# Group-normalised Newton-Schulz matrix square root and spectral convolution with residual adds

A Trainium2 kernel in Tile, and a series of changes to it. Each change is traced through the code, then its result is given.

The main loop steps up to nine `newton` generators, one per group of four channels, round by round; `yield from rest` yields twice, so successive parts of a group lie two rounds apart. Images with `0 < b < FIRST` are far groups, which transpose `v` through DRAM and start about every `FAR` = 3 rounds, later where no lane is free; the others transpose `v` on TensorE and start about every `NEAR` = 5. `four` places the working tiles in `sets` or, for the early groups, by turns in `early`, which `change` later closes to make room for `modes` and `inv`. All PSUM results use one tag `ps` with eight banks, and finished groups pass through `settle`, `forward`, `spectrum`, the weight products and `inverse`. Tile derives the semaphores, `kept` holds chosen instructions in program order, and slots of one tag are handed out in the order of first writes.

## The reference

~~~python
import numpy as np
import jax
import jax.numpy as jnp
def _softmax(x, axis=-1):
    return jax.nn.softmax(x, axis=axis)
def _gelu(x):
    return jax.nn.gelu(x, approximate=True)
def _silu(x):
    return jax.nn.silu(x)
def _sigmoid(x):
    return jax.nn.sigmoid(x)
def _layernorm(x, axis=-1, eps=1e-5):
    m = jnp.mean(x, axis=axis, keepdims=True)
    v = jnp.var(x, axis=axis, keepdims=True)
    return (x - m) / jnp.sqrt(v + eps)
def _scatter_add(tgt, idx, src, axis=0):
    return tgt.at[idx].add(src)
def _segment_sum(src, seg, n):
    return jax.ops.segment_sum(src, seg, n)
kernel_name = 'mk_conv_preact_d2_conv_nchw32_f4a4f8'
def setup_inputs(seed: int = 0):
    np.random.seed(seed)
    _w = jnp.asarray
    def _rec_inputs():
        import jax
        import jax.numpy as jnp
        _gk = jax.random.key(seed)
        x = 0.007807 + 0.1251 * jax.random.normal(jax.random.fold_in(_gk, 1), (32, 32, 128, 128), jnp.float32)
        return x
    x = _rec_inputs()
    def _L0_conv_setup():
        import jax, jax.numpy as jnp
        import numpy as np
        NUM_ITER = 5
        B_S, C, N_C = (32, 32, 128)
        key = jax.random.key(seed)
        X = jax.random.normal(key, (B_S, C, N_C, N_C), dtype=jnp.float32)
        A = jnp.einsum('bcij,bckj->bcik', X, X) / N_C
        A = A + 0.001 * jnp.eye(N_C, dtype=jnp.float32)
        return {'A': A}
    _L0_conv_all = _L0_conv_setup()
    _L0_conv_in = {k: v for k, v in _L0_conv_all.items() if k in ()}
    del _L0_conv_all
    def _L1_conv_setup():
        import jax, jax.numpy as jnp
        import numpy as np
        M1 = 32
        M2 = 32
        key = jax.random.key(seed)
        k1, k2, k3 = jax.random.split(key, 3)
        in_ch, out_ch = (32, 32)
        scale = 1.0 / (in_ch * out_ch)
        x = jax.random.normal(k1, (8, in_ch, 256, 256), dtype=jnp.float32)
        weights1 = scale * jax.random.uniform(k2, (in_ch, out_ch, M1, M2), dtype=jnp.float32)
        weights2 = scale * jax.random.uniform(k3, (in_ch, out_ch, M1, M2), dtype=jnp.float32)
        return {'x': x, 'weights1': weights1, 'weights2': weights2}
    _L1_conv_all = _L1_conv_setup()
    _L1_conv_in = {k: v for k, v in _L1_conv_all.items() if k in ('weights1', 'weights2', )}
    del _L1_conv_all
    return {
        "x": x,
        "L1_conv_weights1": _L1_conv_in["weights1"],
        "L1_conv_weights2": _L1_conv_in["weights2"],
    }
def reference(x, L1_conv_weights1, L1_conv_weights2):
    import jax
    import jax.numpy as jnp
    def _L0_conv_ref(A):
        import jax, jax.numpy as jnp
        import numpy as np
        NUM_ITER = 5
        B_S, C, N_C = (32, 32, 128)
        b_s, c, n_c, _ = A.shape
        A2 = A.reshape(b_s * c, n_c, n_c)
        normA = jnp.sqrt(jnp.sum(A2 * A2, axis=(1, 2)))
        Y = A2 / normA[:, None, None]
        I = jnp.eye(n_c, dtype=A.dtype)[None]
        Z = jnp.broadcast_to(I, A2.shape)
        for _ in range(NUM_ITER):
            T = 0.5 * (3.0 * I - jnp.matmul(Z, Y))
            Y = jnp.matmul(Y, T)
            Z = jnp.matmul(T, Z)
        sA = Y * jnp.sqrt(normA)[:, None, None]
        return sA.reshape(b_s, c, n_c, n_c)
    def _L1_conv_ref(x, weights1, weights2):
        import jax, jax.numpy as jnp
        import numpy as np
        M1 = 32
        M2 = 32
        B, Ci, H, W = x.shape
        Co = weights1.shape[1]
        x_dht = jnp.fft.fftn(x.astype(jnp.complex64), axes=(2, 3)).real
        top = jnp.einsum('bixy,ioxy->boxy', x_dht[:, :, :M1, :M2], weights1)
        bot = jnp.einsum('bixy,ioxy->boxy', x_dht[:, :, -M1:, :M2], weights2)
        out_dht = jnp.zeros((B, Co, H, W), dtype=x.dtype)
        out_dht = out_dht.at[:, :, :M1, :M2].set(top)
        out_dht = out_dht.at[:, :, -M1:, :M2].set(bot)
        y = jnp.fft.ifftn(out_dht.astype(jnp.complex64), axes=(2, 3)).real
        return y
    def _gn(v, G=16, eps=1e-5):
        B_, C_, H_, W_ = v.shape
        g = v.reshape(B_, G, C_ // G, H_, W_)
        m = jnp.mean(g, axis=(2, 3, 4), keepdims=True)
        s = jnp.var(g, axis=(2, 3, 4), keepdims=True)
        return ((g - m) / jnp.sqrt(s + eps)).reshape(v.shape)
    def _ln_c(v, eps=1e-6):
        m = jnp.mean(v, axis=1, keepdims=True)
        s = jnp.var(v, axis=1, keepdims=True)
        return (v - m) / jnp.sqrt(s + eps)
    def _ln_t(v, eps=1e-5):
        m = jnp.mean(v, axis=-1, keepdims=True)
        s = jnp.var(v, axis=-1, keepdims=True)
        return (v - m) / jnp.sqrt(s + eps)
    def _to_tokens(v):
        B_, C_, H_, W_ = v.shape
        return v.reshape(B_, C_, H_ * W_).transpose(0, 2, 1)
    def _from_tokens(t, like):
        B_, C_, H_, W_ = like.shape
        return t.transpose(0, 2, 1).reshape(B_, C_, H_, W_)
    x = x + _L0_conv_ref(_gn(x))
    x = x + _L1_conv_ref(_gn(x), L1_conv_weights1, L1_conv_weights2)
    return x
~~~

## The kernel

This version passes the check below.

~~~python
from contextlib import ExitStack
import concourse.bass as bass
import concourse.tile as tile
from concourse import mybir
from concourse.masks import make_identity
from concourse._compat import with_exitstack
F32 = mybir.dt.float32
AF = mybir.ActivationFunctionType
ALU = mybir.AluOpType
AX = mybir.AxisListType
PSUM = bass.MemoryType.PSUM
DRAM = bass.MemoryType.DRAM
P = 128
B = 32
C = 32
G = 16
LANES, LESS = 9, 5
FAR, NEAR = 27 / 9, 25 / 5
GROUPS = (21, 8, 3)
QA = 3 + 12 ** (1 / 3)
QR = 2 * QA - 9
QD = 39 / QA
EYE = 36 / 16
QS = EYE / QD
MS = -QA * QS
FIRST = GROUPS[0] - 1
MORE = FIRST * 8 + 6
NB = 8
EPS = 1e-5
K = 64
KK = 16
L = 32
T_FW = slice(0, 64)
T_FH = slice(64, 192)
T_IH = slice(192, 320)
T_IW = slice(320, 576)
T_COLS = 576
@with_exitstack
def conv_preact_kernel(
    ctx: ExitStack,
    tc: tile.TileContext,
    x: bass.AP,
    xt_in: bass.AP,
    wk: bass.AP,
    table: bass.AP,
    out: bass.AP,
):
    nc = tc.nc
    const = ctx.enter_context(tc.tile_pool(name="const", bufs=1))
    dram = ctx.enter_context(tc.tile_pool(name="dram", bufs=1, space=DRAM))
    tab = const.tile([P, T_COLS], F32, name="tab")
    nc.sync.dma_start(out=tab, in_=table)
    ident = const.tile([P, P], F32, name="ident")
    make_identity(nc, ident)
    eye1 = const.tile([P, 1, P], F32, name="eye")
    nc.vector.tensor_scalar_mul(eye1[:, 0, :], ident, EYE)
    eye = eye1.to_broadcast([P, 4, P])
    avg_mean = const.tile([P, P], F32, name="avg_mean")
    nc.vector.memset(avg_mean, -1.0 / 512)
    avg_v = const.tile([P, 1], F32, name="avg_v")
    nc.vector.memset(avg_v, 0.5 / (P * P))
    avg_0 = const.tile([P, 1], F32, name="avg_0")
    nc.vector.memset(avg_0, -P * P / 256)
    mid = [dram.tile([P, C, P], F32, name=f"mid{b}", tag=f"mid{b}") for b in range(B)]
    xs, od = [], []
    for i, n in enumerate(GROUPS):
        few = n <= NB
        shape = [KK // 2, P, n, 64] if few else [KK, P, B, 32]
        xs.append(dram.tile(shape, F32, name=f"xs{i}", tag=f"xs{i}"))
        shape = [KK, 4, 32, 8 * C] if few else [KK, 4, B, L * C]
        od.append(dram.tile(shape, F32, name=f"od{i}", tag=f"od{i}"))
    where = [(i, b) for i, n in enumerate(GROUPS) for b in range(n)]
    stp = ctx.enter_context(tc.tile_pool(name="stp", bufs=4))
    up = ctx.enter_context(tc.tile_pool(name="up", bufs=1))
    sp = ctx.enter_context(tc.tile_pool(name="sp", bufs=1))
    small = ctx.enter_context(tc.tile_pool(name="small", bufs=1))
    phase = ctx.enter_context(ExitStack())
    sets = phase.enter_context(tc.tile_pool(name="sets", bufs=1))
    ps8 = ctx.enter_context(tc.tile_pool(name="ps8", bufs=8, space=PSUM))
    first = ExitStack()
    early = first.enter_context(tc.tile_pool(name="early", bufs=1, side="right"))
    modes = inv = None
    diags, plain = [], []
    def change():
        nonlocal modes, inv, early
        first.close()
        early = None
        modes = ctx.enter_context(tc.tile_pool(name="modes", bufs=1, side="right"))
        inv = ctx.enter_context(tc.tile_pool(name="inv", bufs=1, side="right"))
        for i in range(2):
            diags.append(modes.tile([P, 2048], F32, name=f"diag{i}"))
            plain.append(modes.tile([P, 1024], F32, name=f"plain{i}"))
    tail = False
    def page(name):
        return modes.tile([P, 1024], F32, tag="page", name=name, bufs=3)
    def bank():
        return ps8.tile([P, 4, P], F32, tag="ps", name="ps")
    def root(v, n, tag, f=1.0):
        s0 = small.tile([P, n], F32, tag=f"{tag}_s0", name=f"{tag}_s0")
        nc.scalar.activation(s0, v, AF.Sqrt, scale=1.0 / (f * f))
        q = small.tile([P, n], F32, tag=f"{tag}_q", name=f"{tag}_q")
        nc.vector.reciprocal(q, s0)
        nc.vector.tensor_mul(q, q, v)
        nc.vector.scalar_tensor_tensor(q, q, 1.0 / (f * f), s0, ALU.mult, ALU.add)
        s = small.tile([P, n], F32, tag=f"{tag}_s", name=f"{tag}_s", bufs=3)
        nc.vector.tensor_scalar_mul(s, q, 0.5 * f)
        return s
    def moments(st, tag):
        per = st.shape[1] // G
        f = st.rearrange("p (g c) (e t) -> p g (c e) t", c=per, t=3)
        ms = small.tile([P, G], F32, tag=f"{tag}_ms", name=f"{tag}_ms")
        nc.vector.tensor_reduce(ms, f[:, :, :, 1], AX.X, ALU.add)
        yield
        pm = bank()[:, 0, 0:G]
        nc.tensor.matmul(pm, avg_mean, ms, start=True, stop=True)
        nm = small.tile([P, G], F32, tag=f"{tag}_nm", name=f"{tag}_nm", bufs=2)
        nc.vector.tensor_scalar_mul(nm, pm, 2 / per)
        d = small.tile([P, G, 2 * per], F32, tag=f"{tag}_d", name=f"{tag}_d")
        nc.vector.tensor_tensor(
            d, f[:, :, :, 1], nm[:, :, None].to_broadcast([P, G, 2 * per]), ALU.add
        )
        nc.vector.tensor_mul(d, d, d)
        nc.vector.scalar_tensor_tensor(d, d, 128.0 / per, f[:, :, :, 2], ALU.mult, ALU.add)
        return ms, nm, d
    kept = tc.keep_in_program_order
    def prep(b, made):
        st = small.tile([P, C, 6], F32, tag="a_st", name=f"a_st{b}", bufs=2)
        tiles = []
        def load(i):
            t = stp.tile([P, 4, P], F32, tag="xs", name=f"xs{b}_{i}")
            kept(nc.scalar.dma_start(out=t, in_=xt_in[b, :, 4 * i : 4 * i + 4, :]))
            tiles.append(t)
        for i in range(3):
            load(i)
        yield
        for i in range(C // 4):
            for c in range(4):
                nc.vector.bn_stats(st[:, 4 * i + c, :], tiles[i][:, c, :])
            yield
            if i + 3 < C // 4:
                load(i + 3)
        _, nm, d = yield from moments(st, "a")
        q = small.tile([P, C], F32, tag="a_qs", name=f"a_qs{b}")
        nc.vector.tensor_reduce(
            q, d.rearrange("p g (c e) -> p (g c) e", e=2), AX.X, ALU.add
        )
        yield
        pq = bank()[:, 0, 0:C]
        nc.tensor.matmul(pq, avg_mean, q, start=True, stop=True)
        v = small.tile([P, C + G], F32, tag="a_v", name=f"a_v{b}")
        nc.vector.tensor_scalar_mul(v[:, 0:C], pq, -512 / (P * P))
        yield
        vg = small.tile([P, G], F32, tag="a_vg", name=f"a_vg{b}")
        nc.vector.tensor_reduce(
            vg, v[:, 0:C].rearrange("p (g c) -> p g c", c=2), AX.X, ALU.add
        )
        nc.vector.tensor_scalar(v[:, C:], vg, 0.5, EPS, ALU.mult, ALU.add)
        s = root(v, C + G, "a_r")
        iv = small.tile([P, C + G], F32, tag="a_inv", name=f"a_inv{b}")
        nc.vector.reciprocal(iv, s)
        yield
        sc = small.tile([P, C], F32, tag="a_sc", name=f"a_sc{b}", bufs=2)
        nc.vector.tensor_scalar_mul(sc, iv[:, 0:C], MS / P)
        n = small.tile([P, G, 2], F32, tag="a_n", name=f"a_n{b}")
        nc.vector.tensor_tensor(
            n,
            s[:, 0:C].rearrange("p (g c) -> p g c", c=2),
            iv[:, C:, None].to_broadcast([P, G, 2]),
            ALU.mult,
        )
        nn = small.tile([P, C], F32, tag="a_nn", name=f"a_nn{b}")
        nc.vector.tensor_scalar_mul(
            nn, n.rearrange("p g c -> p (g c)"), P * (1.5 / EYE) ** 2
        )
        sn = root(nn, C, "a_t")
        scr = small.tile([P, C], F32, tag="a_scr", name=f"a_scr{b}", bufs=2)
        nc.vector.tensor_scalar_mul(scr, sc, QR * QS / MS)
        off = small.tile([P, G, 2], F32, tag="a_off", name=f"a_off{b}", bufs=2)
        nc.vector.tensor_tensor(
            off,
            scr.rearrange("p (g c) -> p g c", c=2),
            nm[:, :, None].to_broadcast([P, G, 2]),
            ALU.mult,
        )
        off = off.rearrange("p g c -> p (g c)")
        offm = small.tile([P, C], F32, tag="a_offm", name=f"a_offm{b}", bufs=2)
        nc.vector.tensor_scalar_mul(offm, off, MS / (QR * QS))
        made[b] = (nm, sc, offm, sn, scr, off)
        yield
    rooms = dict(b=(4, 2), xt=(10, 4), x=(3, 2), r=(5, 2), v=(3, 3), w=(3, 2), q=(4, 2), y=(4, 2))
    rooms.update(m=(4, 2), mb=(2, 1), t=(3, 2), y4=(2, 2), turn=(0, 4))
    turns = dict.fromkeys(rooms, 0)
    def four(tag, more):
        n, m = rooms[tag]
        if more:
            turns[tag] += 1
            if turns[tag] % (n + m) >= n:
                return early.tile([P, 4, P], F32, tag=tag + "_early", name=tag, bufs=m)
        return sets.tile([P, 4, P], F32, tag=tag, name=tag, bufs=n)
    def taken(ps, tag, more, f=1.0):
        t = four(tag, more)
        if f == 1.0:
            nc.scalar.copy(t, ps)
        else:
            nc.scalar.mul(t, ps, f)
        return t
    def plus(ps, f, t, tag, more):
        s = four(tag, more)
        nc.vector.scalar_tensor_tensor(s, ps, f, t, ALU.mult, ALU.add)
        return s
    def blocks(t):
        return t.rearrange("p c x -> p (c x)").rearrange("p (a c j) -> p a c j", a=4, c=4)
    def plus_eye(mb, far, more):
        r = four("r", more)
        if far:
            nc.gpsimd.tensor_tensor(
                blocks(r).rearrange("p a c j -> p c a j"),
                mb.rearrange("p c (a j) -> p c a j", a=4),
                eye.rearrange("p c (a j) -> p c a j", a=4),
                ALU.add,
            )
        else:
            nc.gpsimd.tensor_tensor(r, mb, eye, ALU.add)
        return r
    def products(lhsT, rhs):
        ps = bank()
        for j in range(4):
            nc.tensor.matmul(ps[:, j, :], lhsT[:, j], rhs[:, j], start=True, stop=True)
        return ps
    def transposed(t):
        ps = bank()
        for j in range(4):
            nc.tensor.transpose(ps[:, j, :], t[:, j, :], ident)
        return ps
    def is_far(b):
        return 0 < b < FIRST
    def has_more(b, g):
        return b * (C // 4) + g < MORE
    raw = {}
    def fetch(b, g):
        xt, t = four("xt", has_more(b, g)), four("b", has_more(b, g))
        kept(nc.scalar.dma_start(out=t, in_=x[b, :, 4 * g : 4 * g + 4, :]))
        kept(nc.scalar.dma_start(out=xt, in_=xt_in[b, :, 4 * g : 4 * g + 4, :]))
        raw[b, g] = xt, t
    norms = []
    def staged(b, g, nm, sc, offm, sn, scr, off):
        m = four("x", has_more(b, g))
        xt, mb = raw.pop((b, g))
        def on_scalar(t, x, offset, scale, c):
            c = slice(c, c + 1)
            kept(
                nc.scalar.activation(t, x, AF.Identity, bias=offset[:, c], scale=scale[:, c])
            )
        for j in range(4):
            c = 4 * g + j
            if j < 2 or not is_far(b):
                kept(
                    nc.gpsimd.tensor_scalar(
                        m[:, j, :],
                        xt[:, j, :],
                        nm[:, c // 2 : c // 2 + 1],
                        sc[:, c : c + 1],
                        ALU.add,
                        ALU.mult,
                    )
                )
            else:
                on_scalar(m[:, j, :], xt[:, j, :], offm, sc, c)
            on_scalar(mb[:, j, :], mb[:, j, :], off, scr, c)
            yield
        ready.append((xt, m, mb, plus_eye(mb, is_far(b), has_more(b, g))))
        yield
    def quartic(m, mb, r, far, more, wide):
        v = plus(products(mb, m), -1 / (QA * QR * QS), m, "v", more)
        if far:
            t = four("turn", more)
            form = "p c (b i) -> p b c i" if wide else "p c (i b) -> p b c i"
            nc.vector.transpose(blocks(t), v.rearrange(form, b=4))
            held = dram.tile([P, 512], F32, name="turn", tag="turn", bufs=8)
            kept(nc.sync.dma_start(out=held, in_=t.rearrange("p c x -> p (c x)")))
            yield from rest
            w = four("w", more)
            wb = blocks(w).rearrange("p a c j -> p a (c j)")
            if wide:
                for b in range(4):
                    rows = slice(32 * b, 32 * b + 32)
                    src = held[:, P * b : P * b + P].rearrange("(a i) x -> i a x", a=4)
                    kept(nc.sync.dma_start(out=wb[rows], in_=src))
            else:
                src = held.rearrange("(a i) (b x) -> (i b) a x", a=4, b=4)
                kept(nc.sync.dma_start(out=wb, in_=src))
            yield from rest
            nc.gpsimd.tensor_tensor(w, w, r, ALU.add)
            w = blocks(w).rearrange("p a c j -> p c a j")
        else:
            yield from rest
            w = plus(transposed(v), 1.0, r, "w", more)
        yield from rest
        q = plus(products(v, w), 1 / (16 * QS * QS), eye, "q", more)
        yield from rest
        return q
    rest = (None, None)
    def newton(g, sn, xt, m, mb, r, far, more):
        q = yield from quartic(m, mb, r, far, more, False)
        y = taken(products(q, m), "y", more, 1 / MS)
        yield from rest
        m = taken(products(q, y), "m", more, MS)
        yield from rest
        mb = taken(transposed(m), "mb", more, QR * QS / MS)
        r = plus_eye(mb, far, more)
        yield from rest
        q = yield from quartic(m, mb, r, far, more, True)
        pw, py = products(q, m), products(q, y)
        w, y = taken(pw, "t", more, 1 / MS), four("y4", more)
        for j in range(4):
            c = 4 * g + j
            nc.scalar.mul(y[:, j, :], py[:, j, :], sn[:, c : c + 1])
        yield from rest
        t = plus(products(w, q), -0.5 * EYE / 1.5, eye, "t", more)
        yield from rest
        nc.vector.tensor_tensor(xt, products(t, y), xt, ALU.add)
        yield
    folds = {}
    settled = []
    def settle(b, g, st, xt):
        kept(nc.sync.dma_start(out=mid[b][:, 4 * g : 4 * g + 4, :], in_=xt))
        if g % 2 == 0:
            folds[b, g // 2] = sets.tile([P, 8, P], F32, tag="fold", name=f"fold{b}_{g}", bufs=3)
        f = folds[b, g // 2][:, 4 * (g % 2) : 4 * (g % 2) + 4, :]
        for half, op in enumerate((ALU.add, ALU.subtract)):
            nc.gpsimd.tensor_tensor(
                f[:, :, 64 * half : 64 * half + 64], xt[:, :, 0:64], xt[:, :, 64:128], op
            )
        for j in range(2):
            nc.vector.bn_stats(
                st[:, 2 * g + j, :], xt[:, 2 * j : 2 * j + 2, :].rearrange("p c h -> p (c h)")
            )
        settled.append((b, g))
        yield
    def forward(b, q, u):
        fs = [folds.pop((b, 2 * q + i)) for i in range(2)]
        ps = bank()
        out = ps.rearrange("p j x -> p (j x)").rearrange("p (c h) -> p c h", h=64)
        cos, sin = (slice(T_FW.start + 32 * i, T_FW.start + 32 * i + 32) for i in range(2))
        for i in (1, 0):
            rows = slice(64 * i + 32, 64 * i + 64)
            kept(
                nc.tensor.matmul(
                    out[rows, :, 1:64], tab[:, sin], fs[i][:, :, 65:128], start=True, stop=True
                )
            )
            rows = slice(64 * i, 64 * i + 32)
            kept(
                nc.tensor.matmul(out[rows], tab[:, cos], fs[i][:, :, 0:64], start=True, stop=True)
            )
        for i in (1, 0):
            rows = slice(64 * i + 32, 64 * i + 64)
            kept(
                nc.tensor.matmul(
                    out[rows, :, 0], tab[:, cos], fs[i][:, :, 64], start=True, stop=True
                )
            )
        sw = sp.tile([P, 4, P], F32, tag="sp", name="sw", bufs=2)
        nc.scalar.copy(sw, ps)
        yield
        ps = transposed(sw)
        for i in range(2):
            c = 8 * q + 4 * i
            nc.scalar.copy(
                u[:, :, :, c : c + 4].rearrange("h s l c -> h (s l) c"),
                ps[:, :, 64 * i : 64 * i + 64].rearrange("h c m -> h m c"),
            )
        yield
    def spectrum(b, u, st):
        uv = u.rearrange("h s (t e l) c -> h s e t (l c)", e=2, l=4)
        ps = [bank() for _ in range(2)]
        for s in range(2):
            for i in range(2):
                for e in range(2):
                    rows = slice(64 * i, 64 * i + 64)
                    nc.tensor.matmul(
                        ps[i][64 * e : 64 * e + 64, 0:2, :],
                        tab[rows, T_FH.start + s * K : T_FH.start + (s + 1) * K],
                        uv[rows, s, e],
                        start=(s == 0),
                        stop=(s == 1),
                    )
        z = sp.tile([P, 4, P], F32, tag="sp", name="z", bufs=2)
        for i in range(2):
            nc.scalar.copy(
                z.rearrange("p t (l i c) -> p (t l) i c", i=2, c=G)[:, :, i, :],
                ps[i].rearrange("p a x -> p (a x)")[:, 0:256].rearrange("p (m c) -> p m c", c=G),
            )
        yield
        ms, _, d = yield from moments(st, "b")
        yield
        q = small.tile([P, G], F32, tag="b_qs", name=f"b_qs{b}")
        nc.vector.tensor_reduce(q, d, AX.X, ALU.add)
        qr = small.tile([P, 8, G], F32, tag="b_qr", name=f"b_qr{b}")
        nc.vector.tensor_copy(qr, q[:, None, :].to_broadcast([P, 8, G]))
        mr = small.tile([P, 2, G], F32, tag="b_mr", name=f"b_mr{b}")
        nc.vector.tensor_copy(mr, ms[:, None, :].to_broadcast([P, 2, G]))
        yield
        pv = bank()[:, 0, :]
        nc.tensor.matmul(
            pv[:, 0:1], qr.rearrange("p l g -> p (l g)"), avg_v, start=True, stop=True
        )
        nc.tensor.matmul(
            pv[0:C, 1:2], mr.rearrange("p c g -> p (c g)"), avg_0, start=True, stop=True
        )
        v = small.tile([P, 2], F32, tag="b_v", name=f"b_v{b}")
        nc.vector.tensor_scalar(v[:, 0:1], pv[:, 0:1], 1.0, EPS, ALU.mult, ALU.add)
        nc.vector.tensor_copy(v[0:C, 1:2], pv[0:C, 1:2])
        yield
        s = root(v[:, 0:1], 1, "b_r", 256.0)
        r = small.tile([P, 1], F32, tag="b_inv", name=f"b_inv{b}")
        nc.vector.reciprocal(r, s)
        yield
        ps = transposed(z)
        spec = sp.tile([P, 4, P], F32, tag="sp", name=f"spec{b}", bufs=2)
        spec = spec.rearrange("p a x -> p (a x)").rearrange("p (k q t) -> p k q t", q=4, t=8)
        nc.scalar.activation(
            spec.rearrange("p k q t -> p t (k q)"),
            ps.rearrange("p t (e k) -> p (t e) k", e=2),
            AF.Identity,
            scale=r,
        )
        nc.vector.scalar_tensor_tensor(
            spec[0:C, 0, 0, 0:1], v[0:C, 1:2], r[0:C], spec[0:C, 0, 0, 0:1], ALU.mult, ALU.add
        )
        yield
        i, j = where[b]
        kept(
            nc.sync.dma_start(
                out=xs[i][:, :, j, :].rearrange("k p m -> p k m"),
                in_=spec.rearrange("p (k e) q t -> p k (e q t)", e=KK // xs[i].shape[0]),
            )
        )
        yield
    def wide_products(i):
        n = GROUPS[i]
        wts = [t.rearrange("p (l q t o) -> p l q t o", l=4, q=4, t=4) for t in diags]
        xks = [t.rearrange("p (b m) -> p b m", b=B) for t in plain]
        def load(step):
            kk, h = divmod(step, 2)
            for l4 in range(4):
                rows = slice(32 * l4, 32 * l4 + 32)
                kept(nc.sync.dma_start(out=wts[h][rows, l4], in_=wk[kk, rows, h]))
            if not h:
                kept(nc.sync.dma_start(out=xks[kk % 2][:, 0:n, :], in_=xs[i][kk, :, 0:n, :]))
        def store(kk, om):
            kept(
                nc.sync.dma_start(
                    out=od[i][kk].rearrange("q b x -> (q b) x"),
                    in_=om,
                )
            )
        for t in diags + plain:
            nc.gpsimd.memset(t, 0.0)
        load(0)
        load(1)
        done = None
        for step in range(2 * KK):
            yield
            kk, h = divmod(step, 2)
            wt, xk = wts[h], xks[kk % 2]
            if not h:
                om = page(f"om{i}_{kk}")
            pm = bank()
            for t in range(4):
                for q in range(4):
                    nc.tensor.matmul(
                        pm[32 * q : 32 * q + 32, t, :],
                        xk[:, :, 8 * q + 4 * h + t],
                        wt[:, :, q, t, :],
                        start=True,
                        stop=True,
                    )
            nc.scalar.copy(
                om.rearrange("p (o l) -> p o l", l=L)[:, :, 16 * h : 16 * h + 16],
                pm.rearrange("p t (l o) -> p o (t l)", l=4),
            )
            if done and not h:
                store(*done)
            if h:
                done = kk, om
            if step + 2 < 2 * KK:
                load(step + 2)
        store(*done)
        yield
    def small_products(i):
        n = GROUPS[i]
        parts = [slice(32 * q, 32 * q + 4 * n) for q in range(4)] if n < NB else [slice(0, P)]
        size = 4 * n * 64
        xks = [
            t[:, size * j : size * j + size].rearrange("p (b m) -> p b m", m=64)
            for t in diags
            for j in range(2048 // size)
        ]
        wts = [t.rearrange("p (e q t o) -> p e q t o", e=2, q=4, t=4) for t in plain] + late_wts
        def load_weights(kk):
            if kk < 2 or not late:
                kept(nc.sync.dma_start(out=wts[kk % len(wts)], in_=wk[kk]))
        def load_spectra(k2):
            for l4 in range(4):
                rows = slice(32 * l4, 32 * l4 + 32)
                kept(
                    nc.sync.dma_start(
                        out=xks[k2 % len(xks)][rows, n * l4 : n * l4 + n, :],
                        in_=xs[i][k2, rows, 0:n, :],
                    )
                )
        def store(k2, om):
            for rows in parts:
                kept(
                    nc.sync.dma_start(
                        out=od[i][2 * k2 : 2 * k2 + 2].rearrange("e q b x -> (q b) e x")[rows],
                        in_=om.rearrange("p (e x) -> p e x", e=2)[rows],
                    )
                )
        for t in diags:
            nc.gpsimd.memset(t, 0.0)
        for kk in range(2):
            load_weights(kk)
        for k2 in range(len(xks)):
            load_spectra(k2)
        done = None
        for kk in range(KK):
            yield
            k2, e = divmod(kk, 2)
            wt, xk = wts[kk % len(wts)], xks[k2 % len(xks)]
            if not e:
                pm = bank()
            for t in range(8):
                for q in range(4):
                    nc.tensor.matmul(
                        pm[32 * q : 32 * q + 4 * n, 2 * e + t // 4, 32 * (t % 4) : 32 * (t % 4) + 32],
                        xk[:, :, 32 * e + 8 * q + t],
                        wt[:, t // 4, q, t % 4, :],
                        start=True,
                        stop=True,
                    )
            if kk + len(wts) < KK:
                load_weights(kk + len(wts))
            if done and not e:
                store(*done)
            if e:
                om = page(f"om{i}_{k2}")[:, 0:512]
                for j, rows in enumerate(parts):
                    copy = nc.vector.tensor_copy if j % 2 else nc.scalar.copy
                    copy(om[rows], pm.rearrange("p a x -> p (a x)")[rows])
                done = k2, om
                if k2 + len(xks) < KK // 2:
                    load_spectra(k2 + len(xks))
        store(*done)
        yield
    obs = {}
    yts = {}
    def load_products(b):
        if b < B and b not in obs:
            g, n = where[b]
            few = GROUPS[g] <= NB
            ob = page(f"or{b}") if few else inv.tile([P, 1024], F32, tag="ob", name=f"ob{b}", bufs=2)
            if few:
                src, dst = od[g][:, :, n : 4 * GROUPS[g] : GROUPS[g], :].rearrange("k q l x -> (k q) l x"), "p (l x) -> p l x"
            else:
                src, dst = od[g][:, :, n, :].rearrange("k q x -> (k q) x"), "p (l x) -> p (l x)"
            for e in range(2):
                kept(nc.sync.dma_start(out=ob[64 * e : 64 * e + 64].rearrange(dst, l=4), in_=src))
            obs[b] = ob
    def load_input(b, e):
        if b >= B or (b, e) in yts:
            return
        yts[b, e] = []
        for i in range(2):
            o = 16 * e + 8 * i
            turn = len(yts) + i
            if late and turn % 2:
                y = late[0].tile([P, 8, P], F32, tag="yt_late", name=f"yt{b}_{o}", bufs=8)
            else:
                y = inv.tile([P, 8, P], F32, tag="yt", name=f"yt{b}_{o}", bufs=6)
            kept(nc.sync.dma_start(out=y, in_=mid[b][:, o : o + 8, :]))
            yts[b, e].append(y)
    stores = []
    def store():
        while stores:
            b, o, y = stores.pop(0)
            kept((nc.scalar if tail else nc.sync).dma_start(out=out[b, :, o : o + 8, :], in_=y))
    sums = []
    def unfold():
        while sums:
            b, o, y, d = sums.pop(0)
            engine = nc.vector if tail and o % 16 else nc.gpsimd
            for half, op in enumerate((ALU.subtract, ALU.add)):
                yh = y[:, :, 64 * half : 64 * half + 64]
                engine.tensor_tensor(yh, yh, d, op)
            stores.append((b, o, y))
    def inverse(b):
        more = where[b][1] < GROUPS[where[b][0]] - 1
        load_products(b)
        load_input(b, 0)
        yield
        ob = obs[b]
        if GROUPS[where[b][0]] <= NB:
            ob = inv.tile([P, 1024], F32, tag="ob", name=f"ob{b}", bufs=2)
            nc.scalar.copy(
                ob.rearrange("p (o t l) -> p o t l", t=8, l=4),
                obs[b].rearrange("p (l t o) -> p o t l", l=4, t=8),
            )
        ob = ob.rearrange("p (e j m) -> p e j m", e=2, j=4)
        if more:
            load_products(b + 1)
        pg = [bank() for _ in range(2)]
        for j in range(4):
            for e in range(2):
                rows = slice(64 * e, 64 * e + 64)
                nc.tensor.matmul(
                    pg[e][:, j, :], ob[rows, e, j, :], tab[rows, T_IH], start=True, stop=True
                )
        gts = []
        for e in range(2):
            gts.append(inv.tile([P, 4, P], F32, tag="gt", name=f"gt{b}_{e}", bufs=3))
            nc.scalar.copy(gts[e], pg[e])
        unfold()
        yield
        for e in range(2):
            store()
            py = [bank().rearrange("p j x -> p (j x)") for _ in range(4)]
            py = [p.rearrange("p (s c h) -> p s c h", s=2, h=64) for p in py]
            cos, sin = (slice(T_IW.start + P * i, T_IW.start + P * i + P) for i in range(2))
            for s, table, h, g in (
                (0, cos, slice(0, 64), slice(0, 64)),
                (1, sin, slice(1, 64), slice(65, 128)),
                (1, cos, slice(0, 1), slice(64, 65)),
            ):
                for i in range(4):
                    rows = slice(32 * i, 32 * i + 32)
                    nc.tensor.matmul(
                        py[i][:, s, :, h],
                        tab[rows, table],
                        gts[e][rows, :, g],
                        start=True,
                        stop=True,
                    )
            d = page(f"d{b}_{e}").rearrange("p (c h) -> p c h", h=64)
            for i in range(2):
                for j in range(2):
                    n = 2 * (1 - i) + j
                    nc.scalar.copy(d[:, 4 * n : 4 * n + 4, :], py[n][:, 1])
                for j in range(2):
                    y = yts[b, e][i][:, 4 * j : 4 * j + 4, :]
                    y = y.rearrange("p c (s h) -> p c s h", s=2)
                    half = py[2 * i + j][:, 0, :, None, :].to_broadcast([P, 4, 2, 64])
                    nc.vector.tensor_tensor(y, half, y, ALU.add)
                unfold()
                sums.append((b, 16 * e + 8 * i, yts[b, e][i], d[:, 8 * i : 8 * i + 8, :]))
                if not i:
                    yield
            if not e:
                load_input(b, 1)
            elif more:
                load_input(b + 1, 0)
            yield
        if not more:
            unfold()
            yield
            store()
    made = {}
    preps = []
    posts = []
    specs = []
    prods = []
    backs = []
    def step(queue):
        while queue and next(queue[0], queue) is queue:
            queue.pop(0)
    late = []
    late_wts = []
    lanes = [None] * LANES
    due = 0
    todo = [(b, g) for b in range(B) for g in range(C // 4)]
    fetches = list(todo)
    stages = list(todo)
    ready = []
    ended = {}
    def stage():
        b, g = stages.pop(0)
        if g == 0:
            while b not in made:
                step(preps)
            if b + 1 < B:
                preps.append(prep(b + 1, made))
        norms.append(staged(b, g, *made[b]))
        if fetches:
            fetch(*fetches.pop(0))
    def end(b, g, xt):
        if g == 0:
            u = up.tile([P, 2, L, G], F32, tag="u", name=f"u{b}")
            st = small.tile([P, G, 6], F32, tag="b_st", name=f"b_st{b}", bufs=2)
            ended[b] = (u, st)
        u, st = ended[b]
        posts.append(settle(b, g, st, xt))
        if g % 4 == 3:
            posts.append(forward(b, g // 4, u))
        if g == C // 4 - 1:
            posts.append(last(b, u, st))
    def last(b, u, st):
        specs.append(spectrum(b, u, st))
        i, n = where[b]
        if n == GROUPS[i] - 1:
            specs.append(follow(i))
        return
        yield
    def follow(i):
        prods.append((small_products if GROUPS[i] <= NB else wide_products)(i))
        backs.append(finish(prods))
        for b in range(B):
            if where[b][0] == i:
                backs.append(inverse(b))
        yield
    def finish(queue):
        while queue:
            yield
    preps.append(prep(0, made))
    fetch(*fetches.pop(0))
    stage()
    fetch(*fetches.pop(0))
    rounds = 0
    while todo or any(lanes) or posts or specs or prods or backs:
        tail = not todo and not any(lanes)
        if early and len(settled) >= MORE:
            change()
        if tail and not posts and not late:
            phase.close()
            late.append(ctx.enter_context(tc.tile_pool(name="late", bufs=1)))
            for kk in range(2, KK):
                late_wts.append(late[0].tile([P, 2, 4, 4, C], F32, name=f"wt{kk}_late"))
                nc.gpsimd.dma_start(out=late_wts[-1], in_=wk[kk])
        for i in range(LANES):
            step(norms)
            far = todo and is_far(todo[0][0])
            under_way = [is_far(lane[0]) for lane in lanes if lane]
            room = far or under_way.count(False) + 0.6 * under_way.count(True) < LESS
            if lanes[i] is None and todo and room and rounds >= due:
                due = max(due, rounds - 1) + (FAR if far else NEAR)
                while norms:
                    step(norms)
                b, g = todo.pop(0)
                xt = ready[0][0]
                lanes[i] = (b, g, xt, newton(g, made[b][3], *ready.pop(0), far, has_more(b, g)))
                if stages:
                    stage()
            if lanes[i] is not None:
                b, g, xt, steps = lanes[i]
                if next(steps, lanes) is lanes:
                    lanes[i] = None
                    end(b, g, xt)
            if i == 1:
                step(preps)
            if i == 2 or tail:
                step(specs)
            if i == 3 or tail:
                step(posts)
            if i == 0 and rounds % 3 or tail:
                step(prods)
            if i == 0 and rounds % 2 or tail and not (posts or specs):
                step(backs)
        rounds += 1
def _order():
    import numpy as np
    return np.concatenate([np.arange(65), np.arange(127, 64, -1)])
def _table():
    import numpy as np
    k = np.concatenate([np.arange(32), np.arange(96, 128)]).reshape(4, KK).T.reshape(K)
    n = _order()
    row = 2 * np.pi * (np.outer(n, k) % P) / P
    col = 2 * np.pi * (np.outer(n, np.arange(L)) % P) / P
    t = np.zeros((P, T_COLS))
    t[:, T_FW] = np.concatenate([np.cos(col), np.sin(col)], 1)
    half = np.concatenate([np.cos(row), -np.sin(row)], 1)[0:64]
    half[0] = np.concatenate([k % 2 == 0, k % 2 == 1])
    t[:, T_FH] = np.tile(half, (2, 1))
    half = np.concatenate([np.cos(row)[0:64], np.sin(row)[0:64]])
    half[0], half[64] = k % 2 == 0, -(k % 2)
    t[:, T_IH] = np.tile(half.T, (2, 1))
    t[:, T_IW] = np.tile(np.concatenate([np.cos(col).T, np.sin(col).T], 1) / (P * P), (4, 1))
    return t.astype(np.float32)
_OUT = (B, P, C, P)
def kernel(**inputs):
    import numpy as np
    import concourse.bacc as bacc
    from concourse.bass_utils import run_bass_kernel_spmd
    nc = bacc.Bacc("TRN2", target_bir_lowering=False, num_devices=1)
    order = _order()
    x = np.asarray(inputs["x"])[:, :, order][..., order]
    w = np.stack([np.asarray(inputs[f"L1_conv_weights{i}"]) for i in (1, 2)])
    w = w.reshape(2, G, 2, 2, 4, 4, 2, KK, 2, 4, 4).transpose(7, 10, 2, 1, 8, 0, 6, 9, 3, 5, 4)
    arrays = {
        "in_x": np.ascontiguousarray(x.transpose(0, 2, 1, 3)),
        "in_xt": np.ascontiguousarray(x.transpose(0, 3, 1, 2)),
        "in_wk": np.ascontiguousarray(w).reshape(KK, P, 2, 4, 4, C),
        "in_table": _table(),
    }
    aps = {
        n: nc.dram_tensor(n, a.shape, mybir.dt.from_np(a.dtype), kind="ExternalInput").ap()
        for n, a in arrays.items()
    }
    args = [aps[f"in_{n}"] for n in ("x", "xt", "wk", "table")]
    args.append(nc.dram_tensor("out", _OUT, F32, kind="ExternalOutput").ap())
    with tile.TileContext(nc) as tc:
        conv_preact_kernel(tc, *args)
    r = run_bass_kernel_spmd(nc, [arrays], core_ids=[0])
    out = np.empty((B, C, P, P), np.float32)
    out[:, :, order[:, None], order[None, :]] = r.results[0]["out"].transpose(0, 2, 3, 1)
    return out
~~~

## The check

Each version is built for the chip and then run in the instruction-level simulator with its race detector on. The run must end, and the outputs must be finite and agree with the reference within bounds. A version can fail by a data race (a PSUM bank conflict among them), a semaphore race, a deadlock, NaN or inf, wrong values, a read of memory that it has not written, or a refusal by the build. The simulator fills memory that was never written with NaN and refuses most reads of bytes that still belong to an earlier tile. Tile gives a tile its slot at its first write; tiles of one tag take their slots in the order in which the code first writes them, while other ready work may be reordered; a deadlock over slots is found when the kernel is built.

## Change 1, to the kernel above

~~~diff
--- before.py
+++ after.py
@@ -187,25 +187,25 @@
         nc.vector.tensor_scalar_mul(offm, off, MS / (QR * QS))
         made[b] = (nm, sc, offm, sn, scr, off)
         yield
-    rooms = dict(b=(4, 2), xt=(10, 4), x=(3, 2), r=(5, 2), v=(3, 3), w=(3, 2), q=(4, 2), y=(4, 2))
-    rooms.update(m=(4, 2), mb=(2, 1), t=(3, 2), y4=(2, 2), turn=(0, 4))
+    rooms = dict(b=(5, 2), xt=(10, 5), x=(4, 3), r=(5, 2), v=(3, 3), w=(3, 2), q=(3, 2), y=(4, 3))
+    rooms.update(m=(4, 2), mb=(2, 2), t=(3, 2), y4=(2, 2), turn=(0, 4))
     turns = dict.fromkeys(rooms, 0)
-    def four(tag, more):
-        n, m = rooms[tag]
-        if more:
+    def four(tag, far):
+        n, more = rooms[tag]
+        if far:
             turns[tag] += 1
-            if turns[tag] % (n + m) >= n:
-                return early.tile([P, 4, P], F32, tag=tag + "_early", name=tag, bufs=m)
+            if turns[tag] % (n + more) >= n:
+                return early.tile([P, 4, P], F32, tag=tag + "_early", name=tag, bufs=more)
         return sets.tile([P, 4, P], F32, tag=tag, name=tag, bufs=n)
-    def taken(ps, tag, more, f=1.0):
-        t = four(tag, more)
+    def taken(ps, tag, far, f=1.0):
+        t = four(tag, far)
         if f == 1.0:
             nc.scalar.copy(t, ps)
         else:
             nc.scalar.mul(t, ps, f)
         return t
-    def plus(ps, f, t, tag, more):
-        s = four(tag, more)
+    def plus(ps, f, t, tag, far):
+        s = four(tag, far)
         nc.vector.scalar_tensor_tensor(s, ps, f, t, ALU.mult, ALU.add)
         return s
     def blocks(t):
~~~

The change alters slot counts in `rooms`, giving `b`, `xt`, `x`, `y` and `mb` more and `q` fewer, and renames parameters of `four`, `taken` and `plus`. Two things are to be checked: whether the enlarged `sets` fits in SBUF beside `modes` and `inv` once `change` has run, and whether three `q` slots in `sets` serve all groups past `MORE` without a circular wait.

A `four` tile is `[P, 4, P]` in F32, 2 KiB per partition. The first numbers of `rooms` now add up to 48 (37 in the first line, 11 in the second), where they were 47. With three `fold` tiles of 4 KiB, `sets` takes 96 + 12 = 108 KiB. `const`, `stp`, `up`, `sp` and `small` take 3.8 + 8 + 4 + 4 + 7.3 = 27.1 KiB. After `change`, `modes` needs 36 KiB and `inv` 38 KiB (`ob` 8, `yt` 24, `gt` 6). The Trainium skill's SBUF page leaves 208 KiB per partition beside the descriptor scratch. 27.1 + 108 + 36 leaves 36.9 KiB, so `inv` does not fit.

Past `MORE`, groups start five rounds apart, write `q` at rounds 4 and 16 of their run, and read each last four rounds later. The third `q` before any new one is at least seven rounds older, so three slots close no circle.

Pools are laid out before any slot is scheduled. The build stops at `inv`.

Verdict: the build refuses it.

Result: the version was refused by the build.

~~~text
ValueError: Not enough space for pool "inv" with 38 kb per partition, max_allocated=0 in MemoryType.SB. There was 36.75 kb per partition left
  Pool allocated at kernel.py:89
  line 811, in kernel: conv_preact_kernel(tc, *args)
~~~

## Change 2, to the kernel above

~~~diff
--- before.py
+++ after.py
@@ -187,25 +187,25 @@
         nc.vector.tensor_scalar_mul(offm, off, MS / (QR * QS))
         made[b] = (nm, sc, offm, sn, scr, off)
         yield
-    rooms = dict(b=(4, 2), xt=(10, 4), x=(3, 2), r=(5, 2), v=(3, 3), w=(3, 2), q=(4, 2), y=(4, 2))
+    rooms = dict(b=(4, 2), xt=(9, 5), x=(3, 2), r=(5, 2), v=(4, 2), w=(3, 2), q=(4, 2), y=(4, 2))
     rooms.update(m=(4, 2), mb=(2, 1), t=(3, 2), y4=(2, 2), turn=(0, 4))
     turns = dict.fromkeys(rooms, 0)
-    def four(tag, more):
-        n, m = rooms[tag]
-        if more:
+    def four(tag, far):
+        n, more = rooms[tag]
+        if far:
             turns[tag] += 1
-            if turns[tag] % (n + m) >= n:
-                return early.tile([P, 4, P], F32, tag=tag + "_early", name=tag, bufs=m)
+            if turns[tag] % (n + more) >= n:
+                return early.tile([P, 4, P], F32, tag=tag + "_early", name=tag, bufs=more)
         return sets.tile([P, 4, P], F32, tag=tag, name=tag, bufs=n)
-    def taken(ps, tag, more, f=1.0):
-        t = four(tag, more)
+    def taken(ps, tag, far, f=1.0):
+        t = four(tag, far)
         if f == 1.0:
             nc.scalar.copy(t, ps)
         else:
             nc.scalar.mul(t, ps, f)
         return t
-    def plus(ps, f, t, tag, more):
-        s = four(tag, more)
+    def plus(ps, f, t, tag, far):
+        s = four(tag, far)
         nc.vector.scalar_tensor_tensor(s, ps, f, t, ALU.mult, ALU.add)
         return s
     def blocks(t):
~~~

The change moves one `xt` slot from `sets` to `early` and one `v` slot from `early` to `sets`, and renames parameters of `four`, `taken` and `plus`. Two things are to be checked: whether nine `xt` slots in `sets` suffice for the groups past `MORE`, and whether the slots that `four` picks for `v` come free without waiting on work that needs them.

`fetch` of group n is traced when `newton` of group n-3 starts, and `settle` reads `xt` last. Of the 166 turns under `MORE`, 154 to 162 leave 0 to 8 modulo 14, so groups 153 to 161 hold the nine `sets` slots. Group 166 takes the slot of 153, a far group started 37 rounds before that fetch and finished after 27. Groups 167 to 174 take the slots of 154 to 161, started at least 40 rounds before the fetch; from 175 on, group n-9 started 30 rounds before the fetch and ends after 23. Each release stands earlier in the code than the write that needs it.

`v` is written twice per group and last read by `products(v, w)`, six rounds later in a far group, four in a near one. Six turns of `v=(4, 2)` span three groups, at least nine rounds. Past `MORE`, writes fall at rounds 0 and 12 of groups five rounds apart, so the fourth `v` back is ten rounds older.

With every release earlier in the code, the first instruction not yet scheduled always finds its slot, and no wait can close a circle. The renamed parameters keep their positions.

Verdict: it passes the check.

Result: the version passed the check.

## Change 3, on top of change 2

~~~diff
--- before.py
+++ after.py
@@ -24,7 +24,6 @@
 QS = EYE / QD
 MS = -QA * QS
 FIRST = GROUPS[0] - 1
-MORE = FIRST * 8 + 6
 NB = 8
 EPS = 1e-5
 K = 64
@@ -70,7 +69,7 @@
         shape = [KK, 4, 32, 8 * C] if few else [KK, 4, B, L * C]
         od.append(dram.tile(shape, F32, name=f"od{i}", tag=f"od{i}"))
     where = [(i, b) for i, n in enumerate(GROUPS) for b in range(n)]
-    stp = ctx.enter_context(tc.tile_pool(name="stp", bufs=4))
+    stp = ctx.enter_context(tc.tile_pool(name="stp", bufs=5))
     up = ctx.enter_context(tc.tile_pool(name="up", bufs=1))
     sp = ctx.enter_context(tc.tile_pool(name="sp", bufs=1))
     small = ctx.enter_context(tc.tile_pool(name="small", bufs=1))
@@ -210,8 +209,8 @@
         return s
     def blocks(t):
         return t.rearrange("p c x -> p (c x)").rearrange("p (a c j) -> p a c j", a=4, c=4)
-    def plus_eye(mb, far, more):
-        r = four("r", more)
+    def plus_eye(mb, far):
+        r = four("r", far)
         if far:
             nc.gpsimd.tensor_tensor(
                 blocks(r).rearrange("p a c j -> p c a j"),
@@ -234,17 +233,15 @@
         return ps
     def is_far(b):
         return 0 < b < FIRST
-    def has_more(b, g):
-        return b * (C // 4) + g < MORE
     raw = {}
     def fetch(b, g):
-        xt, t = four("xt", has_more(b, g)), four("b", has_more(b, g))
+        xt, t = four("xt", is_far(b)), four("b", is_far(b))
         kept(nc.scalar.dma_start(out=t, in_=x[b, :, 4 * g : 4 * g + 4, :]))
         kept(nc.scalar.dma_start(out=xt, in_=xt_in[b, :, 4 * g : 4 * g + 4, :]))
         raw[b, g] = xt, t
     norms = []
     def staged(b, g, nm, sc, offm, sn, scr, off):
-        m = four("x", has_more(b, g))
+        m = four("x", is_far(b))
         xt, mb = raw.pop((b, g))
         def on_scalar(t, x, offset, scale, c):
             c = slice(c, c + 1)
@@ -268,18 +265,18 @@
                 on_scalar(m[:, j, :], xt[:, j, :], offm, sc, c)
             on_scalar(mb[:, j, :], mb[:, j, :], off, scr, c)
             yield
-        ready.append((xt, m, mb, plus_eye(mb, is_far(b), has_more(b, g))))
-        yield
-    def quartic(m, mb, r, far, more, wide):
-        v = plus(products(mb, m), -1 / (QA * QR * QS), m, "v", more)
+        ready.append((xt, m, mb, plus_eye(mb, is_far(b))))
+        yield
+    def quartic(m, mb, r, far, wide):
+        v = plus(products(mb, m), -1 / (QA * QR * QS), m, "v", far)
         if far:
-            t = four("turn", more)
+            t = four("turn", far)
             form = "p c (b i) -> p b c i" if wide else "p c (i b) -> p b c i"
             nc.vector.transpose(blocks(t), v.rearrange(form, b=4))
             held = dram.tile([P, 512], F32, name="turn", tag="turn", bufs=8)
             kept(nc.sync.dma_start(out=held, in_=t.rearrange("p c x -> p (c x)")))
             yield from rest
-            w = four("w", more)
+            w = four("w", far)
             wb = blocks(w).rearrange("p a c j -> p a (c j)")
             if wide:
                 for b in range(4):
@@ -294,29 +291,29 @@
             w = blocks(w).rearrange("p a c j -> p c a j")
         else:
             yield from rest
-            w = plus(transposed(v), 1.0, r, "w", more)
+            w = plus(transposed(v), 1.0, r, "w", far)
         yield from rest
-        q = plus(products(v, w), 1 / (16 * QS * QS), eye, "q", more)
+        q = plus(products(v, w), 1 / (16 * QS * QS), eye, "q", far)
         yield from rest
         return q
     rest = (None, None)
-    def newton(g, sn, xt, m, mb, r, far, more):
-        q = yield from quartic(m, mb, r, far, more, False)
-        y = taken(products(q, m), "y", more, 1 / MS)
+    def newton(g, sn, xt, m, mb, r, far):
+        q = yield from quartic(m, mb, r, far, False)
+        y = taken(products(q, m), "y", far, 1 / MS)
         yield from rest
-        m = taken(products(q, y), "m", more, MS)
+        m = taken(products(q, y), "m", far, MS)
         yield from rest
-        mb = taken(transposed(m), "mb", more, QR * QS / MS)
-        r = plus_eye(mb, far, more)
+        mb = taken(transposed(m), "mb", far, QR * QS / MS)
+        r = plus_eye(mb, far)
         yield from rest
-        q = yield from quartic(m, mb, r, far, more, True)
+        q = yield from quartic(m, mb, r, far, True)
         pw, py = products(q, m), products(q, y)
-        w, y = taken(pw, "t", more, 1 / MS), four("y4", more)
+        w, y = taken(pw, "t", far, 1 / MS), four("y4", far)
         for j in range(4):
             c = 4 * g + j
             nc.scalar.mul(y[:, j, :], py[:, j, :], sn[:, c : c + 1])
         yield from rest
-        t = plus(products(w, q), -0.5 * EYE / 1.5, eye, "t", more)
+        t = plus(products(w, q), -0.5 * EYE / 1.5, eye, "t", far)
         yield from rest
         nc.vector.tensor_tensor(xt, products(t, y), xt, ALU.add)
         yield
@@ -728,7 +725,7 @@
     rounds = 0
     while todo or any(lanes) or posts or specs or prods or backs:
         tail = not todo and not any(lanes)
-        if early and len(settled) >= MORE:
+        if early and len(settled) >= FIRST * (C // 4):
             change()
         if tail and not posts and not late:
             phase.close()
@@ -747,7 +744,7 @@
                     step(norms)
                 b, g = todo.pop(0)
                 xt = ready[0][0]
-                lanes[i] = (b, g, xt, newton(g, made[b][3], *ready.pop(0), far, has_more(b, g)))
+                lanes[i] = (b, g, xt, newton(g, made[b][3], *ready.pop(0), far))
                 if stages:
                     stage()
             if lanes[i] is not None:
~~~

The change selects `early` slots by `is_far` instead of `has_more`, calls `change` at `FIRST * (C // 4)` settled groups, and gives `stp` five buffers. Two things are to be checked: whether every group holding `early` tiles has finished with them when `len(settled)` reaches that count, and whether `stp` with five buffers fits in SBUF beside `sets`, `modes` and `inv`.

(20, 0) starts three rounds after (19, 7) and ends 23 rounds into its run, where the far group needs 27. So (20, 0) enters `posts` at round 26, (19, 7) at 27, and the 160th settled group is (20, 0). The `xt` of (19, 7) is far turn 152, and 152 % 14 = 12 is not below 9, so it lies in `early`. Its `settle`, which stores, folds and measures `xt`, is traced after `first.close()`. The count does not cover that tile.

`stp` with five 2 KiB buffers takes 10 KiB; with `const` 3.8, `up` 4, `sp` 4 and `small` 7.3 this is 29.1 KiB. `sets` holds 47 slots and three folds, 94 + 12 = 106 KiB, and `modes` 36 KiB. Of the 208 KiB that the Trainium skill's SBUF page leaves, 36.9 KiB remain for `inv`, which needs 8 + 24 + 6 = 38 KiB.

Pools are laid out before anything is scheduled or simulated, so the build is refused for `inv`.

Verdict: the build refuses it.

Result: the version was refused by the build.

~~~text
ValueError: Not enough space for pool "inv" with 38 kb per partition, max_allocated=0 in MemoryType.SB. There was 36.75 kb per partition left
  Pool allocated at kernel.py:88
  line 808, in kernel: conv_preact_kernel(tc, *args)
~~~

## Change 4, on top of change 2

~~~diff
--- before.py
+++ after.py
@@ -24,7 +24,6 @@
 QS = EYE / QD
 MS = -QA * QS
 FIRST = GROUPS[0] - 1
-MORE = FIRST * 8 + 6
 NB = 8
 EPS = 1e-5
 K = 64
@@ -70,7 +69,7 @@
         shape = [KK, 4, 32, 8 * C] if few else [KK, 4, B, L * C]
         od.append(dram.tile(shape, F32, name=f"od{i}", tag=f"od{i}"))
     where = [(i, b) for i, n in enumerate(GROUPS) for b in range(n)]
-    stp = ctx.enter_context(tc.tile_pool(name="stp", bufs=4))
+    stp = ctx.enter_context(tc.tile_pool(name="stp", bufs=3))
     up = ctx.enter_context(tc.tile_pool(name="up", bufs=1))
     sp = ctx.enter_context(tc.tile_pool(name="sp", bufs=1))
     small = ctx.enter_context(tc.tile_pool(name="small", bufs=1))
@@ -102,7 +101,7 @@
         nc.vector.reciprocal(q, s0)
         nc.vector.tensor_mul(q, q, v)
         nc.vector.scalar_tensor_tensor(q, q, 1.0 / (f * f), s0, ALU.mult, ALU.add)
-        s = small.tile([P, n], F32, tag=f"{tag}_s", name=f"{tag}_s", bufs=3)
+        s = small.tile([P, n], F32, tag=f"{tag}_s", name=f"{tag}_s", bufs=2)
         nc.vector.tensor_scalar_mul(s, q, 0.5 * f)
         return s
     def moments(st, tag):
@@ -187,8 +186,8 @@
         nc.vector.tensor_scalar_mul(offm, off, MS / (QR * QS))
         made[b] = (nm, sc, offm, sn, scr, off)
         yield
-    rooms = dict(b=(4, 2), xt=(9, 5), x=(3, 2), r=(5, 2), v=(4, 2), w=(3, 2), q=(4, 2), y=(4, 2))
-    rooms.update(m=(4, 2), mb=(2, 1), t=(3, 2), y4=(2, 2), turn=(0, 4))
+    rooms = dict(b=(5, 2), xt=(10, 5), x=(4, 3), r=(5, 2), v=(3, 3), w=(3, 2), q=(3, 2), y=(4, 3))
+    rooms.update(m=(3, 3), mb=(2, 2), t=(3, 2), y4=(2, 2), turn=(0, 4))
     turns = dict.fromkeys(rooms, 0)
     def four(tag, far):
         n, more = rooms[tag]
@@ -210,8 +209,8 @@
         return s
     def blocks(t):
         return t.rearrange("p c x -> p (c x)").rearrange("p (a c j) -> p a c j", a=4, c=4)
-    def plus_eye(mb, far, more):
-        r = four("r", more)
+    def plus_eye(mb, far):
+        r = four("r", far)
         if far:
             nc.gpsimd.tensor_tensor(
                 blocks(r).rearrange("p a c j -> p c a j"),
@@ -234,17 +233,15 @@
         return ps
     def is_far(b):
         return 0 < b < FIRST
-    def has_more(b, g):
-        return b * (C // 4) + g < MORE
     raw = {}
     def fetch(b, g):
-        xt, t = four("xt", has_more(b, g)), four("b", has_more(b, g))
+        xt, t = four("xt", is_far(b)), four("b", is_far(b))
         kept(nc.scalar.dma_start(out=t, in_=x[b, :, 4 * g : 4 * g + 4, :]))
         kept(nc.scalar.dma_start(out=xt, in_=xt_in[b, :, 4 * g : 4 * g + 4, :]))
         raw[b, g] = xt, t
     norms = []
     def staged(b, g, nm, sc, offm, sn, scr, off):
-        m = four("x", has_more(b, g))
+        m = four("x", is_far(b))
         xt, mb = raw.pop((b, g))
         def on_scalar(t, x, offset, scale, c):
             c = slice(c, c + 1)
@@ -268,18 +265,18 @@
                 on_scalar(m[:, j, :], xt[:, j, :], offm, sc, c)
             on_scalar(mb[:, j, :], mb[:, j, :], off, scr, c)
             yield
-        ready.append((xt, m, mb, plus_eye(mb, is_far(b), has_more(b, g))))
-        yield
-    def quartic(m, mb, r, far, more, wide):
-        v = plus(products(mb, m), -1 / (QA * QR * QS), m, "v", more)
+        ready.append((xt, m, mb, plus_eye(mb, is_far(b))))
+        yield
+    def quartic(m, mb, r, far, wide):
+        v = plus(products(mb, m), -1 / (QA * QR * QS), m, "v", far)
         if far:
-            t = four("turn", more)
+            t = four("turn", far)
             form = "p c (b i) -> p b c i" if wide else "p c (i b) -> p b c i"
             nc.vector.transpose(blocks(t), v.rearrange(form, b=4))
             held = dram.tile([P, 512], F32, name="turn", tag="turn", bufs=8)
             kept(nc.sync.dma_start(out=held, in_=t.rearrange("p c x -> p (c x)")))
             yield from rest
-            w = four("w", more)
+            w = four("w", far)
             wb = blocks(w).rearrange("p a c j -> p a (c j)")
             if wide:
                 for b in range(4):
@@ -294,29 +291,29 @@
             w = blocks(w).rearrange("p a c j -> p c a j")
         else:
             yield from rest
-            w = plus(transposed(v), 1.0, r, "w", more)
+            w = plus(transposed(v), 1.0, r, "w", far)
         yield from rest
-        q = plus(products(v, w), 1 / (16 * QS * QS), eye, "q", more)
+        q = plus(products(v, w), 1 / (16 * QS * QS), eye, "q", far)
         yield from rest
         return q
     rest = (None, None)
-    def newton(g, sn, xt, m, mb, r, far, more):
-        q = yield from quartic(m, mb, r, far, more, False)
-        y = taken(products(q, m), "y", more, 1 / MS)
+    def newton(g, sn, xt, m, mb, r, far):
+        q = yield from quartic(m, mb, r, far, False)
+        y = taken(products(q, m), "y", far, 1 / MS)
         yield from rest
-        m = taken(products(q, y), "m", more, MS)
+        m = taken(products(q, y), "m", far, MS)
         yield from rest
-        mb = taken(transposed(m), "mb", more, QR * QS / MS)
-        r = plus_eye(mb, far, more)
+        mb = taken(transposed(m), "mb", far, QR * QS / MS)
+        r = plus_eye(mb, far)
         yield from rest
-        q = yield from quartic(m, mb, r, far, more, True)
+        q = yield from quartic(m, mb, r, far, True)
         pw, py = products(q, m), products(q, y)
-        w, y = taken(pw, "t", more, 1 / MS), four("y4", more)
+        w, y = taken(pw, "t", far, 1 / MS), four("y4", far)
         for j in range(4):
             c = 4 * g + j
             nc.scalar.mul(y[:, j, :], py[:, j, :], sn[:, c : c + 1])
         yield from rest
-        t = plus(products(w, q), -0.5 * EYE / 1.5, eye, "t", more)
+        t = plus(products(w, q), -0.5 * EYE / 1.5, eye, "t", far)
         yield from rest
         nc.vector.tensor_tensor(xt, products(t, y), xt, ALU.add)
         yield
@@ -728,7 +725,7 @@
     rounds = 0
     while todo or any(lanes) or posts or specs or prods or backs:
         tail = not todo and not any(lanes)
-        if early and len(settled) >= MORE:
+        if early and len(settled) >= FIRST * (C // 4):
             change()
         if tail and not posts and not late:
             phase.close()
@@ -747,7 +744,7 @@
                     step(norms)
                 b, g = todo.pop(0)
                 xt = ready[0][0]
-                lanes[i] = (b, g, xt, newton(g, made[b][3], *ready.pop(0), far, has_more(b, g)))
+                lanes[i] = (b, g, xt, newton(g, made[b][3], *ready.pop(0), far))
                 if stages:
                     stage()
             if lanes[i] is not None:
~~~

The change selects `early` slots by `is_far`, calls `change` at `FIRST * (C // 4)` settled groups, redistributes `rooms`, and reduces the buffers of `stp` and of the result of `root`. Two things are to be checked: whether two buffers for `sn` cover every image whose `newton` reads are outstanding, and whether every `early` tile has had its last use when `change` closes the pool.

Count rounds from the start of (19, 7). `prep(21)` starts there and writes `sn` in its fourteenth step; the buffers hold images 19 and 20, and (19, 7) reads its own at 22. Alone, that write only waits, since its readers are in image 21.

(20, 0) ends at 26, (19, 7) at 27, so (20, 0) is the 160th settled. By then `newton` of (19, 7) is traced whole, and its `xt` is far turn 152, 152 % 15 = 2, in `sets`. `early` has no use left.

The third place is `m=(3, 3)`. Far turns 150 to 152 leave 0, 1, 2 modulo 6, so (19, 5), (19, 6) and (19, 7) fill all three `sets` slots until `pw` at 16, 19 and 22. (20, 0) starts at 3, uses `sets` only, writes `m` at 11 and transposes it at 13. Its `m` waits for a `pw`; each `pw` bank follows the bank of `transposed(m)` in tag `ps`; that bank's first write reads the waiting `m`. The circle is closed, and `sn` of image 21 is stuck behind (19, 7).

Verdict: it deadlocks.

Result: the version deadlocked.

~~~text
DeadlockException: Deadlock detected!
Tile m_22717 (needed by I-22718, InstActivation from kernel.py::204) is waiting for a slot of tag 'm' (without tag= or offset=, a tile's tag is its name) of pool 'sets' (bufs=3); all of that tag's slots are held by m_22350, m_22526, m_22637.
Tile a_t_s_22840 (needed by I-22841, InstTensorScalarPtr from kernel.py::105) is waiting for a slot of tag 'a_t_s' (without tag= or offset=, a tile's tag is its name) of pool 'small' (bufs=2); all of that tag's slots are held by a_t_s_20625, a_t_s_21738.
If the tiles on a line above must be live at the same time, raise bufs= for their tag or give some of them another tag.
  line 807, in kernel: with tile.TileContext(nc) as tc:
~~~

## Change 5, on top of change 2

~~~diff
--- before.py
+++ after.py
@@ -24,7 +24,6 @@
 QS = EYE / QD
 MS = -QA * QS
 FIRST = GROUPS[0] - 1
-MORE = FIRST * 8 + 6
 NB = 8
 EPS = 1e-5
 K = 64
@@ -70,7 +69,7 @@
         shape = [KK, 4, 32, 8 * C] if few else [KK, 4, B, L * C]
         od.append(dram.tile(shape, F32, name=f"od{i}", tag=f"od{i}"))
     where = [(i, b) for i, n in enumerate(GROUPS) for b in range(n)]
-    stp = ctx.enter_context(tc.tile_pool(name="stp", bufs=4))
+    stp = ctx.enter_context(tc.tile_pool(name="stp", bufs=3))
     up = ctx.enter_context(tc.tile_pool(name="up", bufs=1))
     sp = ctx.enter_context(tc.tile_pool(name="sp", bufs=1))
     small = ctx.enter_context(tc.tile_pool(name="small", bufs=1))
@@ -187,8 +186,8 @@
         nc.vector.tensor_scalar_mul(offm, off, MS / (QR * QS))
         made[b] = (nm, sc, offm, sn, scr, off)
         yield
-    rooms = dict(b=(4, 2), xt=(9, 5), x=(3, 2), r=(5, 2), v=(4, 2), w=(3, 2), q=(4, 2), y=(4, 2))
-    rooms.update(m=(4, 2), mb=(2, 1), t=(3, 2), y4=(2, 2), turn=(0, 4))
+    rooms = dict(b=(5, 2), xt=(10, 5), x=(4, 3), r=(5, 2), v=(3, 3), w=(3, 2), q=(3, 2), y=(4, 3))
+    rooms.update(m=(3, 3), mb=(2, 2), t=(3, 2), y4=(2, 2), turn=(0, 4))
     turns = dict.fromkeys(rooms, 0)
     def four(tag, far):
         n, more = rooms[tag]
@@ -210,8 +209,8 @@
         return s
     def blocks(t):
         return t.rearrange("p c x -> p (c x)").rearrange("p (a c j) -> p a c j", a=4, c=4)
-    def plus_eye(mb, far, more):
-        r = four("r", more)
+    def plus_eye(mb, far):
+        r = four("r", far)
         if far:
             nc.gpsimd.tensor_tensor(
                 blocks(r).rearrange("p a c j -> p c a j"),
@@ -234,17 +233,15 @@
         return ps
     def is_far(b):
         return 0 < b < FIRST
-    def has_more(b, g):
-        return b * (C // 4) + g < MORE
     raw = {}
     def fetch(b, g):
-        xt, t = four("xt", has_more(b, g)), four("b", has_more(b, g))
+        xt, t = four("xt", is_far(b)), four("b", is_far(b))
         kept(nc.scalar.dma_start(out=t, in_=x[b, :, 4 * g : 4 * g + 4, :]))
         kept(nc.scalar.dma_start(out=xt, in_=xt_in[b, :, 4 * g : 4 * g + 4, :]))
         raw[b, g] = xt, t
     norms = []
     def staged(b, g, nm, sc, offm, sn, scr, off):
-        m = four("x", has_more(b, g))
+        m = four("x", is_far(b))
         xt, mb = raw.pop((b, g))
         def on_scalar(t, x, offset, scale, c):
             c = slice(c, c + 1)
@@ -268,18 +265,18 @@
                 on_scalar(m[:, j, :], xt[:, j, :], offm, sc, c)
             on_scalar(mb[:, j, :], mb[:, j, :], off, scr, c)
             yield
-        ready.append((xt, m, mb, plus_eye(mb, is_far(b), has_more(b, g))))
-        yield
-    def quartic(m, mb, r, far, more, wide):
-        v = plus(products(mb, m), -1 / (QA * QR * QS), m, "v", more)
+        ready.append((xt, m, mb, plus_eye(mb, is_far(b))))
+        yield
+    def quartic(m, mb, r, far, wide):
+        v = plus(products(mb, m), -1 / (QA * QR * QS), m, "v", far)
         if far:
-            t = four("turn", more)
+            t = four("turn", far)
             form = "p c (b i) -> p b c i" if wide else "p c (i b) -> p b c i"
             nc.vector.transpose(blocks(t), v.rearrange(form, b=4))
             held = dram.tile([P, 512], F32, name="turn", tag="turn", bufs=8)
             kept(nc.sync.dma_start(out=held, in_=t.rearrange("p c x -> p (c x)")))
             yield from rest
-            w = four("w", more)
+            w = four("w", far)
             wb = blocks(w).rearrange("p a c j -> p a (c j)")
             if wide:
                 for b in range(4):
@@ -294,29 +291,29 @@
             w = blocks(w).rearrange("p a c j -> p c a j")
         else:
             yield from rest
-            w = plus(transposed(v), 1.0, r, "w", more)
+            w = plus(transposed(v), 1.0, r, "w", far)
         yield from rest
-        q = plus(products(v, w), 1 / (16 * QS * QS), eye, "q", more)
+        q = plus(products(v, w), 1 / (16 * QS * QS), eye, "q", far)
         yield from rest
         return q
     rest = (None, None)
-    def newton(g, sn, xt, m, mb, r, far, more):
-        q = yield from quartic(m, mb, r, far, more, False)
-        y = taken(products(q, m), "y", more, 1 / MS)
+    def newton(g, sn, xt, m, mb, r, far):
+        q = yield from quartic(m, mb, r, far, False)
+        y = taken(products(q, m), "y", far, 1 / MS)
         yield from rest
-        m = taken(products(q, y), "m", more, MS)
+        m = taken(products(q, y), "m", far, MS)
         yield from rest
-        mb = taken(transposed(m), "mb", more, QR * QS / MS)
-        r = plus_eye(mb, far, more)
+        mb = taken(transposed(m), "mb", far, QR * QS / MS)
+        r = plus_eye(mb, far)
         yield from rest
-        q = yield from quartic(m, mb, r, far, more, True)
+        q = yield from quartic(m, mb, r, far, True)
         pw, py = products(q, m), products(q, y)
-        w, y = taken(pw, "t", more, 1 / MS), four("y4", more)
+        w, y = taken(pw, "t", far, 1 / MS), four("y4", far)
         for j in range(4):
             c = 4 * g + j
             nc.scalar.mul(y[:, j, :], py[:, j, :], sn[:, c : c + 1])
         yield from rest
-        t = plus(products(w, q), -0.5 * EYE / 1.5, eye, "t", more)
+        t = plus(products(w, q), -0.5 * EYE / 1.5, eye, "t", far)
         yield from rest
         nc.vector.tensor_tensor(xt, products(t, y), xt, ALU.add)
         yield
@@ -728,7 +725,7 @@
     rounds = 0
     while todo or any(lanes) or posts or specs or prods or backs:
         tail = not todo and not any(lanes)
-        if early and len(settled) >= MORE:
+        if early and len(settled) >= FIRST * (C // 4):
             change()
         if tail and not posts and not late:
             phase.close()
@@ -747,7 +744,7 @@
                     step(norms)
                 b, g = todo.pop(0)
                 xt = ready[0][0]
-                lanes[i] = (b, g, xt, newton(g, made[b][3], *ready.pop(0), far, has_more(b, g)))
+                lanes[i] = (b, g, xt, newton(g, made[b][3], *ready.pop(0), far))
                 if stages:
                     stage()
             if lanes[i] is not None:
~~~

The change selects `early` slots by `is_far`, calls `change` at `FIRST * (C // 4)` settled groups, redistributes `rooms`, and gives `stp` three buffers. Two things are to be checked: whether the `sets` slots alone serve groups outside `is_far` without a circular wait, and whether `settled` can reach the new count only after every far group has made its last use of `early`.

Count rounds from the start of (19, 7). Far turns of `m=(3, 3)` go to `sets` while the turn modulo 6 is below 3. Turns 150, 151 and 152 leave 0, 1 and 2, so (19, 5), (19, 6) and (19, 7), started at -6, -3 and 0, fill all three slots. Each reads `m` last in `pw = products(q, m)`, 22 rounds into its run: 16, 19 and 22.

(20, 0) is outside `is_far`, starts at 3, writes its `m` at 11 and runs `transposed(m)` at 13. Its `m` needs one of those three slots, so it waits for a `pw`. Banks of tag `ps` are first written in code order, so every one of these `pw` banks comes after the bank of `transposed(m)`. The first write of that bank reads the `m` that has no slot. The circle is closed: deadlock.

As traced, (20, 0) ends at 26, before (19, 7) at 27, and is the 160th settled. The `newton` of (19, 7) is then traced whole, and its `xt`, turn 152 with 152 % 15 = 2, is in `sets`. Closing `early` cuts off no read.

Verdict: it deadlocks.

Result: the version deadlocked.

~~~text
DeadlockException: Deadlock detected!
Tile m_22717 (needed by I-22718, InstActivation from kernel.py::204) is waiting for a slot of tag 'm' (without tag= or offset=, a tile's tag is its name) of pool 'sets' (bufs=3); all of that tag's slots are held by m_22350, m_22526, m_22637.
If the tiles on a line above must be live at the same time, raise bufs= for their tag or give some of them another tag.
  line 807, in kernel: with tile.TileContext(nc) as tc:
~~~
